# A change to a kernel

A Trainium2 kernel in raw Bass for eight cores. Each change is traced through the code before it is run; then its result is given, and at the end why.

## The inputs

From the reference program:

~~~python
kernel_name = 'mk_seq_preln_d1_jaxref_2048_c3ff24'
def setup_inputs(seed: int = 0):
    np.random.seed(seed)
    _w = jnp.asarray
    def _L0_attn_setup():
        import jax, jax.numpy as jnp
        import numpy as np
        EPS = 1e-06
        N_HEADS = 16
        D_NOPE = 128
        D_ROPE = 64
        def rmsnorm(x, g):
            xf = x.astype(jnp.float32)
            n = xf * jax.lax.rsqrt(jnp.mean(xf * xf, axis=-1, keepdims=True) + EPS)
            return n.astype(x.dtype) * g
        def rope(x):
            S, D = (x.shape[-2], x.shape[-1])
            freqs = 1.0 / 10000.0 ** (jnp.arange(0, D, 2, dtype=jnp.float32) / D)
            ang = jnp.arange(S, dtype=jnp.float32)[:, None] * freqs
            ang = jnp.repeat(ang, 2, axis=-1)
            cos, sin = (jnp.cos(ang), jnp.sin(ang))
            x2 = x.reshape(*x.shape[:-1], D // 2, 2)
            xr = jnp.stack([-x2[..., 1], x2[..., 0]], axis=-1).reshape(x.shape)
            return x * cos + xr * sin
        key = jax.random.key(seed)
        ks = jax.random.split(key, 9)
        def w(k, shape):
            return jax.random.normal(k, shape, dtype=jnp.float32) * shape[0] ** (-0.5)
        return {'x': jax.random.normal(ks[0], (2, 2048, 2048), dtype=jnp.float32), 'w_dq': w(ks[1], (2048, 512)), 'g_q': jnp.ones((512,), dtype=jnp.float32), 'w_uq': w(ks[2], (512, 3072)), 'w_dkv': w(ks[3], (2048, 512)), 'g_kv': jnp.ones((512,), dtype=jnp.float32), 'w_ukrope': w(ks[4], (2048, 64)), 'w_uv': w(ks[5], (512, 2048)), 'w_uknope': w(ks[6], (512, 2048)), 'w_o': w(ks[7], (2048, 2048))}
    _L0_attn_in = _L0_attn_setup()
    def _L0_ffn_setup():
        import jax, jax.numpy as jnp
        import numpy as np
        EPS = 1e-08
        def _quantize(w):
            gamma = jnp.mean(jnp.abs(w))
            return jnp.clip(jnp.round(w / (gamma + EPS)), -1.0, 1.0)
        def _bitlinear(x, w):
            return jnp.matmul(x, _quantize(w).T)
        key = jax.random.key(seed)
        k1, k2, k3, k4 = jax.random.split(key, 4)
        d, h = (2048, 5632)
        x = jax.random.normal(k1, (4, 2048, d), dtype=jnp.float32)
        w1 = jax.random.normal(k2, (h, d), dtype=jnp.float32)
        w2 = jax.random.normal(k3, (h, d), dtype=jnp.float32)
        w3 = jax.random.normal(k4, (d, h), dtype=jnp.float32)
        return {'x': x, 'w1': w1, 'w2': w2, 'w3': w3}
    _L0_ffn_in = _L0_ffn_setup()
    _d = {
        "L0_attn_x": _L0_attn_in["x"],
        "L0_attn_w_dq": _L0_attn_in["w_dq"],
        "L0_attn_g_q": _L0_attn_in["g_q"],
        "L0_attn_w_uq": _L0_attn_in["w_uq"],
        "L0_attn_w_dkv": _L0_attn_in["w_dkv"],
        "L0_attn_g_kv": _L0_attn_in["g_kv"],
        "L0_attn_w_ukrope": _L0_attn_in["w_ukrope"],
        "L0_attn_w_uv": _L0_attn_in["w_uv"],
        "L0_attn_w_uknope": _L0_attn_in["w_uknope"],
        "L0_attn_w_o": _L0_attn_in["w_o"],
        "L0_ffn_w1": _L0_ffn_in["w1"],
        "L0_ffn_w2": _L0_ffn_in["w2"],
        "L0_ffn_w3": _L0_ffn_in["w3"],
    }
    _x0 = _d["L0_attn_x"]
    _d["L0_attn_x"] = jax.random.normal(jax.random.fold_in(jax.random.key(seed), 1), (8, 2048, 2048), dtype=_x0.dtype)
    del _x0
    return _d
~~~

## The kernel

This version passes the check below. Parts that the changes do not touch are left out, as marked.

~~~python
from contextlib import ExitStack
import numpy as np
import ml_dtypes
import concourse.bass as bass
import concourse.mybir as mybir
from concourse.bass_utils import run_bass_kernel_spmd
F32 = mybir.dt.float32
BF16 = mybir.dt.bfloat16
AF = mybir.ActivationFunctionType
OP = mybir.AluOpType
AX = mybir.AxisListType
S, D, H, DN, DR, DQ, DKV, HD = 2048, 2048, 16, 128, 64, 512, 512, 5632
NT, KC, HC = S // 128, D // 128, HD // 128
NEG_MASK = -30000.0
QSCALE = float(1.0 / np.sqrt(np.float64(192.0)))
N_CORES = 8
NS = 8 * H
PW = 17 * 128
VW = 130
LW = 1088
TILES = [t for i in range(8) for t in (i, 15 - i)]
CHUNKS = [(m, r, h) for m in range(3) for r in range(HC) for h in range(2)]
ABS_LAT = 2
ABS_OUT = 4
_CACHE = {}
def _chunk_schedule():
# ... lines 27 to 31 left out
    for s in range(NS):
        h, i = divmod(s, 8)
        if h < 15 and i in (1, 2, 3, 5, 6, 7):
            att[s] = [c]
            c += 1
# ... lines 37 to 40 left out
LAT_ABS, ATT_ABS, OUT_ABS, N_EARLY = _chunk_schedule()
def _ffn_chunks():
    out, c = {}, N_EARLY
    for i in range(88):
        n = 2 if i % 5 == 4 else 1
        out[i] = [x for x in range(c, c + n) if x < len(CHUNKS)]
        c += n
    return out
FFN_ABS = _ffn_chunks()
def _b_slot(h, i):
    if h >= 15:
        return None
    if i in (0, 2):
        if h >= 12:
            return None
        return ("r", h // 4 + 1, 2 * (h % 4) + i // 2)
    j = {1: 0, 4: 1, 5: 2, 6: 3}.get(i)
    return None if j is None else ("v", h + 1, j)
def _a_slot(h, i):
    if h >= 15:
        return None
    return ("q" if i % 2 == 0 else "k", h + 1, i // 2)
# ... lines 63 to 76 left out
SA, SD = _slot_counts()
def _rope_index(key):
    return 8 * key[1] + key[2]
def build():
    nc = bass.Bass("TRN2", target_bir_lowering=False,
                   dynamic_dma_scratch_size=8192)
    x_hbm = nc.dram_tensor("x", [S, D], F32, kind="ExternalInput")
    wlat_hbm = nc.dram_tensor("w_lat", [128, KC * LW], F32,
                              kind="ExternalInput")
    gq_hbm = nc.dram_tensor("g_q", [128, DQ], F32, kind="ExternalInput")
    gkv_hbm = nc.dram_tensor("g_kv", [128, DKV], F32, kind="ExternalInput")
    wh_hbm = nc.dram_tensor("w_head", [H, 128, 4 * 384], F32,
                            kind="ExternalInput")
    wr_hbm = nc.dram_tensor("w_rope", [4, 128, 4 * 256], F32,
                            kind="ExternalInput")
    wo_hbm = nc.dram_tensor("w_o", [D, D], F32, kind="ExternalInput")
    w_hbm = [nc.dram_tensor(n, [HD, D], F32, kind="ExternalInput")
             for n in ("w1_p", "w2_p", "w3_p")]
    idn_hbm = nc.dram_tensor("idn", [128, 128], BF16, kind="ExternalInput")
    mask_hbm = nc.dram_tensor("maskd", [128, 128], BF16, kind="ExternalInput")
    qc_hbm = nc.dram_tensor("q_c", [128, S], F32, kind="ExternalInput")
    qs_hbm = nc.dram_tensor("q_s", [128, S], F32, kind="ExternalInput")
    kc_hbm = nc.dram_tensor("k_c", [128, NT * 32], F32, kind="ExternalInput")
    ks_hbm = nc.dram_tensor("k_s", [128, NT * 32], F32, kind="ExternalInput")
    y_hbm = nc.dram_tensor("y", [S, D], F32, kind="ExternalOutput")
    xnew_hbm = nc.dram_tensor("x_new", [S, D], F32, kind="Internal")
    gsum_hbm = nc.dram_tensor("gsum", [128], F32, kind="Internal")
    wt_hbm = [nc.dram_tensor(n, [HC, 128, D], BF16, kind="Internal")
              for n in ("w1qT", "w2qT", "w3qT")]
    def sem(name):
        return nc.alloc_semaphore(name=name)
    place = [nc.sbuf_base + (-nc.sbuf_base) % 32]
    def sb(name, cols, dt, at=None):
        size = cols * (4 if dt == F32 else 2)
        if at is None:
            at = place[0]
            place[0] = at + size + (-size) % 32
        t = nc.alloc_sbuf_tensor_at(name, [128, cols], dt, offset=at)
        return t, at
    BB, bb_at = sb("BB", NT * 2048, BF16)
    gpart, _ = sb("gpart", len(CHUNKS), F32)
    stat, _ = sb("stat", 256, F32)
    tcol, _ = sb("tcol", 8, F32)
    cst, _ = sb("cst", 4, F32)
    gb = [sb(f"gb{i}", 1024, F32)[0] for i in range(2)]
    ffn_at = place[0]
    idn_sb, _ = sb("idn_sb", 128, BF16)
    mask_sb, _ = sb("mask_sb", 128, BF16)
    onesr, _ = sb("onesr", 128, F32)
    krt, _ = sb("krt", 256, F32)
    main_at = place[0]
    L, _ = sb("L", 9 * 2048, BF16)
    cos_sb, cos_at = sb("cos_sb", 2048, F32)
    sin_sb, sin_at = sb("sin_sb", 2048, F32)
    qn, kn, qr, vv, hd_at = [], [], [], [], []
    for i in range(2):
        t, at = sb(f"qn{i}", 2048, BF16)
        qn.append(t)
        hd_at.append(at)
        kn.append(sb(f"kn{i}", 2048, BF16)[0])
        t, at = sb(f"qr{i}", 2048, BF16)
        qr.append(t)
        hd_at.append(at)
        vv.append(sb(f"v{i}", NT * VW, BF16)[0])
    epr, opr, eo_at = [], [], []
    for i in range(2):
        t, at = sb(f"epr{i}", 2048, BF16)
        epr.append(t)
        eo_at.append(at)
        t, at = sb(f"opr{i}", 2048, BF16)
        opr.append(t)
        eo_at.append(at)
    wh0, wh_at = sb("wh0", 1536, BF16)
    wh = [wh0, sb("wh1", 1536, BF16)[0]]
    wr = [sb(f"wr{i}", 1024, BF16)[0] for i in range(2)]
    rt = [sb(f"rt{i}", 512, F32)[0] for i in range(2)]
    P0, p_at = sb("P0", PW, BF16)
    P1, p1_at = sb("P1", PW, BF16)
    P2, p2_at = sb("P2", PW, BF16)
    P = [P0, P1, P2]
    PT = [sb(f"PT{i}", PW, BF16)[0] for i in range(3)]
    assert place[0] <= nc.sbuf_usable_end, place[0]
    wlat, _ = sb("wlat", KC * LW, BF16, at=bb_at)
    at = bb_at + KC * LW * 2
    xT = [sb(f"xT{i}", 2048, BF16, at=at + 4096 * i)[0] for i in range(3)]
    at += 3 * 4096
    lt = [sb(f"lt{i}", 2048, BF16, at=at + 4096 * i)[0] for i in range(2)]
    at += 2 * 4096
    tok = [sb(f"tok{i}", 1152, BF16, at=at + 2304 * i)[0] for i in range(3)]
    assert at + 3 * 2304 <= bb_at + NT * 4096
    xs = [sb(f"xs{i}", 2048, F32, at=p_at + 8192 * i)[0] for i in range(3)]
    ktc, _ = sb("ktc", 512, F32, at=hd_at[2])
    kts, _ = sb("kts", 512, F32, at=hd_at[2] + 2048)
    gq_sb, _ = sb("gq_sb", 512, F32, at=hd_at[2] + 4096)
    sq = [sb(f"sq{i}", 512, F32, at=hd_at[3] + 2048 * i)[0] for i in range(2)]
    gkv_sb, _ = sb("gkv_sb", 512, F32, at=hd_at[2] + 6144)
    wo_at = ([cos_at, cos_at + 4096, sin_at, sin_at + 4096]
             + eo_at[0:2]
             + [L_at for L_at in range(main_at, main_at + 8 * 4096, 4096)]
             + eo_at[2:4])
    wo = [sb(f"wo{k}", 2048, BF16, at=wo_at[k])[0] for k in range(KC)]
    xo = [sb(f"xo{i}", 2048, F32, at=hd_at[i])[0] for i in range(4)]
    ot = [sb(f"ot{i}", 2048, BF16, at=wh_at + 4096 * i)[0] for i in range(3)]
    lo = [sb("lo0", 2048, BF16, at=p2_at)[0], sb("lo1", 2048, BF16, at=p_at)[0]]
    ps = nc.alloc_psum_tensor("ps", [128, 4096], F32)
    PP, PO = 6 * 512, 7 * 512
    s_c, s_i = sem("const"), sem("init")
    with nc.Block("init") as blk:
        @blk.sync
        def _(e):
            e.dma_start(idn_sb[:, :], idn_hbm.ap()).then_inc(s_c, 16)
            e.dma_start(mask_sb[:, :], mask_hbm.ap()).then_inc(s_c, 16)
            e.dma_start(ktc[:, :], kc_hbm.ap()).then_inc(s_c, 16)
            e.dma_start(kts[:, :], ks_hbm.ap()).then_inc(s_c, 16)
            e.dma_start(gq_sb[:, :], gq_hbm.ap()).then_inc(s_c, 16)
            e.dma_start(gkv_sb[:, :], gkv_hbm.ap()).then_inc(s_c, 16)
            e.wait_ge(s_c, 96)
        @blk.vector
        def _(e):
            e.memset(onesr[:, :], 1.0)
            e.memset(cst[:, 0:1], 1e-5)
            e.memset(cst[:, 1:2], 1e-6)
            for i in range(2):
                e.memset(vv[i][:, :], 1.0)
    s_x = [sem(f"x{i}") for i in range(3)]
    s_xT = [sem(f"xT{i}") for i in range(3)]
    s_L = [sem(f"L{i}") for i in range(4)]
    s_wl = [sem(f"wl{i}") for i in range(4)]
    s_wh = [sem(f"wh{i}") for i in range(2)]
    s_wr = [sem(f"wr{i}") for i in range(2)]
    s_cs = sem("cossin")
    s_bn, s_sd, s_nm = sem("bn"), sem("sd"), sem("nm")
    s_lat, s_rs, s_tok = sem("lat"), sem("rs"), sem("tok")
    s_g = [sem(f"g{i}") for i in range(2)]
    s_ga = sem("ga")
    s_sa, s_sd2 = sem("slot_act"), sem("slot_dve")
    s_ea, s_ed, s_rp = sem("evac_act"), sem("evac_dve"), sem("rope")
    s_qr = [sem(f"qr{i}") for i in range(2)]
    s_sA, s_sB, s_sC = sem("scA"), sem("scB"), sem("scC")
    s_mn, s_mC = sem("maxAB"), sem("maxC")
    s_eA, s_eB, s_eC = sem("expA"), sem("expB"), sem("expC")
    s_pt = [sem(f"pt{i}") for i in range(3)]
    s_pv, s_oe = sem("pv"), sem("oe")
    s_wo = sem("wo")
    s_xo = [sem(f"xo{i}") for i in range(4)]
    s_ot = [sem(f"ot{i}") for i in range(3)]
    s_wp, s_ad, s_ob = sem("wp"), sem("ad"), sem("ob")
    s_os, s_on = sem("osd"), sem("on")
    s_xw = [sem(f"xw{i}") for i in range(4)]
    s_bb = [sem(f"bb{i}") for i in range(2)]
    def chunk_src(c):
        m, r, hf = CHUNKS[c]
        return w_hbm[m].ap()[r * 128:(r + 1) * 128,
                             hf * 1024:(hf + 1) * 1024]
    with nc.Block("main") as blk:
        @blk.sync
        def _(e):
            def xload(t):
                if t >= 3:
                    e.wait_ge(s_nm, t - 2)
                e.dma_start(xs[t % 3][:, :],
                            x_hbm.ap()[t * 128:(t + 1) * 128, :]
                            ).then_inc(s_x[t % 3], 16)
            def gload(c):
                if c >= 2:
                    e.wait_ge(s_ga, c - 1)
                e.dma_start(gb[c % 2][:, :], chunk_src(c)
                            ).then_inc(s_g[c % 2], 16)
            def ltrans(t):
                e.wait_ge(s_tok, t + 1)
                if t >= 4:
                    e.wait_ge(s_L[t % 4], 16 * (t // 4))
                e.dma_start_transpose(
                    L[:, :].rearrange("p (a b) -> p a b", b=2048)
                    [:, :, t * 128:(t + 1) * 128],
                    tok[t % 3][:, :]).then_inc(s_L[t % 4], 16)
            for t in range(3):
                xload(t)
            e.dma_start(cos_sb[:, :], qc_hbm.ap()).then_inc(s_cs, 16)
            e.dma_start(sin_sb[:, :], qs_hbm.ap()).then_inc(s_cs, 16)
            for c in LAT_ABS[0]:
                gload(c)
            for t in range(NT):
                e.wait_ge(s_nm, t + 1)
                if t >= 3:
                    e.wait_ge(s_lat, t - 2)
                e.dma_start_transpose(
                    xT[t % 3][:, :].rearrange("p (a b) -> p a b", b=128),
                    lt[t % 2][:, :]).then_inc(s_xT[t % 3], 16)
                if t + 3 < NT:
                    xload(t + 3)
                if t >= 2:
                    ltrans(t - 2)
                if t + 1 < NT:
                    for c in LAT_ABS[t + 1]:
                        gload(c)
            ltrans(NT - 2)
            ltrans(NT - 1)
            for c in ATT_ABS.get(0, []) + ATT_ABS.get(1, []):
                gload(c)
            def otrans(n):
                t = TILES[n]
                e.wait_ge(s_oe, 121 + n // 2)
                if n >= 3:
                    e.wait_ge(s_wp, 4 * (n - 2))
                e.dma_start_transpose(
                    ot[n % 3][:, :].rearrange("p (a b) -> p a b", b=128),
                    BB[:, t * 2048:(t + 1) * 2048]
                ).then_inc(s_ot[n % 3], 16)
            def xoload(n):
                t = TILES[n]
                if n >= 4:
                    e.wait_ge(s_xw[n % 4], 16 * (n // 4))
                e.dma_start(xo[n % 4][:, :],
                            x_hbm.ap()[t * 128:(t + 1) * 128, :]
                            ).then_inc(s_xo[n % 4], 16)
            for s in range(NS):
                e.wait_ge(s_eC, s + 1)
                if s >= 3:
                    e.wait_ge(s_pv, s - 2)
                e.dma_start_transpose(
                    PT[s % 3][:, :].rearrange("p (a b) -> p a b", b=128),
                    P[s % 3][:, :]).then_inc(s_pt[s % 3], 16)
                for c in ATT_ABS.get(s + 2, []):
                    gload(c)
                if s == 122:
                    e.wait_ge(s_sC, 120)
                    xoload(0)
                    e.wait_ge(s_pv, 120)
                    xoload(1)
                if s == 123:
                    e.wait_ge(s_sa, SA[("k", 15, 3)])
                    e.wait_ge(s_sd2, SD[("v", 15, 3)])
                if s >= 123 and s <= 125:
                    otrans(s - 123)
            xoload(2)
            e.wait_ge(s_pv, 128)
            xoload(3)
            for c in OUT_ABS[0][0:2]:
                gload(c)
            out_c = [c for n in range(14) for c in OUT_ABS[n]][2:]
            for n in range(NT):
                if n + 3 < NT:
                    otrans(n + 3)
                for c in out_c[4 * n:4 * n + 4]:
                    gload(c)
                t = TILES[n]
                e.wait_ge(s_ad, 4 * (n + 1))
                e.dma_start(xnew_hbm.ap()[t * 128:(t + 1) * 128, :],
                            xo[n % 4][:, :]).then_inc(s_xw[n % 4], 16)
                if n >= 1 and n + 3 < NT:
                    xoload(n + 3)
                e.wait_ge(s_on, n + 1)
                e.dma_start_transpose(
                    BB[:, t * 2048:(t + 1) * 2048]
                    .rearrange("p (a b) -> p a b", b=128),
                    lo[n % 2][:, :]).then_inc(s_bb[n % 2], 16)
            for i in range(4):
                e.wait_ge(s_xw[i], 64)
            for i in range(2):
                e.wait_ge(s_bb[i], 128)
        @blk.gpsimd
        def _(e):
            for q in range(4):
                e.dma_start(wlat[:, q * 4 * LW:(q + 1) * 4 * LW],
                            wlat_hbm.ap()[:, q * 4 * LW:(q + 1) * 4 * LW]
                            ).then_inc(s_wl[q], 16)
            def wrload(g):
                e.dma_start(wr[g % 2][:, :], wr_hbm.ap()[g, :, :]
                            ).then_inc(s_wr[g % 2], 16)
            def whload(h):
                e.dma_start(wh[h % 2][:, :], wh_hbm.ap()[h, :, :]
                            ).then_inc(s_wh[h % 2], 16)
            wrload(0)
            whload(0)
            wrload(1)
            whload(1)
            def rope(key):
                g, m = key[1], key[2]
                c = slice(m * 256, (m + 1) * 256)
                e.wait_ge(s_ed, SD[key])
                e.tensor_tensor(epr[g % 2][:, c], rt[0][:, 0:256],
                                rt[1][:, 256:512], op=OP.subtract)
                e.tensor_tensor(opr[g % 2][:, c], rt[0][:, 256:512],
                                rt[1][:, 0:256], op=OP.add
                                ).then_inc(s_rp, 1)
            def qassemble(h):
                g, hl = divmod(h, 4)
                r = slice(32 * hl, 32 * hl + 32)
                e.wait_ge(s_rp, 8 * (g + 1))
                if h >= 2:
                    e.wait_ge(s_sC, 8 * (h - 1))
                e.dma_start(qr[h % 2][0:32, :], epr[g % 2][r, :]
                            ).then_inc(s_qr[h % 2], 16)
                e.dma_start(qr[h % 2][32:64, :], opr[g % 2][r, :]
                            ).then_inc(s_qr[h % 2], 16)
                e.dma_start(qr[h % 2][64:96, :], epr[g % 2][r, :]
                            ).then_inc(s_qr[h % 2], 16)
                e.dma_start(qr[h % 2][96:128, :], opr[g % 2][r, :]
                            ).then_inc(s_qr[h % 2], 16)
            def woload(k):
                e.dma_start(wo[k][:, :],
                            wo_hbm.ap()[k * 128:(k + 1) * 128, :]
                            ).then_inc(s_wo, 16)
            for m in range(8):
                rope(("r", 0, m))
            qassemble(0)
            for h in range(H):
                if h + 2 < H:
                    e.wait_ge(s_sa, SA[("k", h, 3)])
                    e.wait_ge(s_sd2, SD[("v", h, 3)])
                    whload(h + 2)
                if h in (0, 4):
                    e.wait_ge(s_sd2, SD[("r", h // 4, 7)])
                    wrload(h // 4 + 2)
                if h < 12:
                    if h % 4 == 0 and h >= 4:
                        e.wait_ge(s_qr[1], 64 * (h // 2))
                    rope(_b_slot(h, 0))
                    rope(_b_slot(h, 2))
                elif h == 12:
                    e.wait_ge(s_ed, SD[("r", 3, 7)])
                    woload(0)
                    woload(1)
                elif h == 13:
                    woload(2)
                    woload(3)
                elif h == 14:
                    e.wait_ge(s_qr[1], 64 * 6)
                    woload(4)
                    woload(5)
                if h + 1 < H:
                    qassemble(h + 1)
            e.wait_ge(s_sa, SA[("k", 15, 3)])
            e.wait_ge(s_sd2, SD[("v", 15, 3)])
            for k in range(6, 14):
                woload(k)
            e.wait_ge(s_qr[1], 64 * 8)
            woload(14)
            woload(15)
        @blk.tensor
        def _(e):
            bank_free = {}
            def slot(key, bank):
                kind = key[0]
                c0 = bank * 512
                if kind == "r":
                    g, m = key[1], key[2]
                    e.wait_ge(s_wr[g % 2], 16 * (g // 2 + 1))
                    for half in range(2):
                        for kc in range(4):
                            ins = e.matmul(
                                ps[:, c0 + half * 256:c0 + half * 256 + 256],
                                wr[g % 2][:, kc * 256 + half * 128:
                                          kc * 256 + half * 128 + 128],
                                L[:, kc * 2048 + m * 256:
                                  kc * 2048 + (m + 1) * 256],
                                start=(kc == 0), stop=(kc == 3))
                    ins.then_inc(s_sd2, 1)
                    return
                h, j = key[1], key[2]
                w = wh[h % 2]
                e.wait_ge(s_wh[h % 2], 16 * (h // 2 + 1))
                if kind == "v":
                    for tl in range(4):
                        for kc in range(4):
                            c = (4 + kc) * 2048 + (4 * j + tl) * 128
                            ins = e.matmul(
                                ps[:, c0 + tl * 128:c0 + (tl + 1) * 128],
                                L[:, c:c + 128],
                                w[:, kc * 384 + 256:kc * 384 + 384],
                                start=(kc == 0), stop=(kc == 3))
                    ins.then_inc(s_sd2, 1)
                    return
                lo_ = 0 if kind == "q" else 1
                for kc in range(4):
                    c = (4 * lo_ + kc) * 2048 + j * 512
                    ins = e.matmul(
                        ps[:, c0:c0 + 512],
                        w[:, kc * 384 + lo_ * 128:kc * 384 + lo_ * 128 + 128],
                        L[:, c:c + 512], start=(kc == 0), stop=(kc == 3))
                ins.then_inc(s_sa, 1)
            def group(j):
                for i in range(4):
                    e.wait_ge(s_L[i], 16 * (j + 1))
                keys = [("r", 0, 2 * j), ("r", 0, 2 * j + 1), ("q", 0, j),
                        ("k", 0, j), ("v", 0, j)]
                for n, key in enumerate(keys):
                    bank = 6 + (5 * j + n) % 2
                    prev = bank_free.get(bank)
                    if prev is not None:
                        if prev[0] in ("q", "k"):
                            e.wait_ge(s_ea, SA[prev])
                        else:
                            e.wait_ge(s_ed, SD[prev])
                    slot(key, bank)
                    bank_free[bank] = key
            for t in range(NT):
                b0 = 1536 * (t % 2)
                e.wait_ge(s_xT[t % 3], 16 * (t // 3 + 1))
                if t >= 2:
                    e.wait_ge(s_tok, t - 1)
                for kc in range(KC):
                    if t == 0 and kc % 4 == 0:
                        e.wait_ge(s_wl[kc // 4], 16)
                    x_ = xT[t % 3][:, kc * 128:(kc + 1) * 128]
                    st, sp = (kc == 0), (kc == KC - 1)
                    e.matmul(ps[:, b0:b0 + 512], x_,
                             wlat[:, kc * LW:kc * LW + 512],
                             start=st, stop=sp)
                    e.matmul(ps[:, b0 + 512:b0 + 1024], x_,
                             wlat[:, kc * LW + 512:kc * LW + 1024],
                             start=st, stop=sp)
                    ins = e.matmul(ps[:, b0 + 1024:b0 + 1088], x_,
                                   wlat[:, kc * LW + 1024:kc * LW + 1088],
                                   start=st, stop=sp)
                ins.then_inc(s_lat, 1)
                if t in (6, 10):
                    group((t - 6) // 4)
            group(2)
            group(3)
            def scores(h, qi, k0, k1, col, done):
                hp = h % 2
                q0 = qi * 128
                diag = (k1 == qi + 1)
                spans = [(c, min(512, k1 * 128 - c))
                         for c in range(k0 * 128, k1 * 128, 512)]
                for c, n in spans:
                    o = col + c - k0 * 128
                    e.matmul(ps[:, o:o + n], qn[hp][:, q0:q0 + 128],
                             kn[hp][:, c:c + n], start=True, stop=False)
                for x, (c, n) in enumerate(spans):
                    o = col + c - k0 * 128
                    r = 64 * (x % 2)
                    ins = e.matmul(
                        ps[:, o:o + n], qr[hp][r:r + 64, q0:q0 + 128],
                        L[r:r + 64, 8 * 2048 + c:8 * 2048 + c + n],
                        start=False, stop=not (diag and x == len(spans) - 1))
                if diag:
                    o = col + (qi - k0) * 128
                    ins = e.matmul(ps[:, o:o + 128], idn_sb[:, :],
                                   mask_sb[:, :], start=False, stop=True)
                ins.then_inc(done, 1)
            def pv_small(s):
                h, i = divmod(s, 8)
                e.wait_ge(s_pt[s % 3], 16 * (s // 3 + 1))
                e.wait_ge(s_oe, s)
                if i == 0:
                    e.wait_ge(s_ed, SD[("v", h, 3)])
                for kt in range(i + 1):
                    e.matmul(ps[:, PO:PO + 129],
                             PT[s % 3][:, kt * 128:(kt + 1) * 128],
                             vv[h % 2][:, kt * VW:kt * VW + 129],
                             start=(kt == 0), stop=(kt == i))
            def pv_big(s):
                h, i = divmod(s, 8)
                for kt in range(16 - i):
                    b = i + 1 + kt
                    ins = e.matmul(ps[:, PO + 256:PO + 385],
                                   PT[s % 3][:, b * 128:(b + 1) * 128],
                                   vv[h % 2][:, kt * VW:kt * VW + 129],
                                   start=(kt == 0), stop=(kt == 15 - i))
                ins.then_inc(s_pv, 1)
            for s in range(NS):
                h, i = divmod(s, 8)
                if s == 0:
                    e.wait_ge(s_tok, NT)
                if i == 0:
                    e.wait_ge(s_ea, SA[("k", h, 3)])
                    e.wait_ge(s_qr[h % 2], 64 * (h // 2 + 1))
                if s > 0:
                    e.wait_ge(s_eA, s)
                scores(h, 15 - i, 0, 8, 0, s_sA)
                if s >= 2:
                    pv_small(s - 2)
                if s > 0:
                    e.wait_ge(s_eB, s)
                if i == 0 and h > 0:
                    e.wait_ge(s_ed, SD[("v", h, 3)])
                scores(h, 15 - i, 8, 16 - i, 1024, s_sB)
                if s > 0:
                    e.wait_ge(s_eC, s)
                if i == 4 and _b_slot(h, 2):
                    e.wait_ge(s_ed, SD[_b_slot(h, 2)])
                elif i == 4 and _b_slot(h, 1):
                    e.wait_ge(s_ed, SD[_b_slot(h, 1)])
                scores(h, i, 0, i + 1, 2048, s_sC)
                if _a_slot(h, i):
                    e.wait_ge(s_ea, SA[_a_slot(h, i)] - 1)
                    slot(_a_slot(h, i), 6)
                if s >= 2:
                    pv_big(s - 2)
                if _b_slot(h, i):
                    e.wait_ge(s_ed, SD[_b_slot(h, i)] - 1)
                    slot(_b_slot(h, i), 5 if i < 4 else 3)
            for n in range(NT):
                o0 = 2048 * (n % 2)
                e.wait_ge(s_ot[n % 3], 16 * (n // 3 + 1))
                if n == 0:
                    e.wait_ge(s_eB, NS)
                    e.wait_ge(s_wo, 16 * KC)
                if n == 1:
                    e.wait_ge(s_eC, NS)
                    e.wait_ge(s_oe, NS)
                for q in range(4):
                    if n >= 2:
                        e.wait_ge(s_ad, 4 * (n - 2) + q + 1)
                    for kc in range(KC):
                        ins = e.matmul(
                            ps[:, o0 + q * 512:o0 + (q + 1) * 512],
                            ot[n % 3][:, kc * 128:(kc + 1) * 128],
                            wo[kc][:, q * 512:(q + 1) * 512],
                            start=(kc == 0), stop=(kc == KC - 1))
                    ins.then_inc(s_wp, 1)
                if n == 0:
                    for s in (NS - 2, NS - 1):
                        pv_small(s)
                        pv_big(s)
        @blk.scalar
        def _(e):
            def absum(c):
                e.wait_ge(s_g[c % 2], 16 * (c // 2 + 1))
                e.activation(gb[c % 2][:, :], gb[c % 2][:, :], AF.Abs,
                             accum_out=gpart[:, c:c + 1]).then_inc(s_ga, 1)
            def evac(key, bank):
                kind, h, j = key
                e.wait_ge(s_sa, SA[key])
                dst = (qn if kind == "q" else kn)[h % 2]
                e.activation(dst[:, j * 512:(j + 1) * 512],
                             ps[:, bank * 512:(bank + 1) * 512], AF.Copy,
                             scale=QSCALE if kind == "q" else 1.0
                             ).then_inc(s_ea, 1)
            def lnsqrt(t):
                e.wait_ge(s_bn, t + 1)
                c = 32 + 2 * (t % 2)
                e.activation(stat[:, 36 + t % 2:37 + t % 2],
                             stat[:, c + 1:c + 2], AF.Sqrt,
                             bias=cst[:, 0:1]).then_inc(s_sd, 1)
            def rms(t):
                b0 = 1536 * (t % 2)
                c = 40 + 2 * (t % 2)
                e.wait_ge(s_lat, t + 1)
                for k in range(2):
                    e.activation(sq[k][:, :],
                                 ps[:, b0 + 512 * k:b0 + 512 * k + 512],
                                 AF.Square, accum_out=stat[:, c + k:c + k + 1])
                e.drain()
                e.activation(stat[:, c + 4:c + 6], stat[:, c:c + 2], AF.Sqrt,
                             scale=1.0 / 512.0, bias=cst[:, 1:2]
                             ).then_inc(s_rs, 1)
            def qk_group(j):
                evac(("q", 0, j), 6 + (5 * j + 2) % 2)
                evac(("k", 0, j), 6 + (5 * j + 3) % 2)
            lnsqrt(0)
            for t in range(NT + 2):
                if t + 1 < NT:
                    lnsqrt(t + 1)
                if t >= 2:
                    rms(t - 2)
                if t in (8, 12):
                    qk_group((t - 8) // 4)
                for c in LAT_ABS.get(t, []):
                    absum(c)
            qk_group(2)
            qk_group(3)
            for s in range(NS):
                h, i = divmod(s, 8)
                if _a_slot(h, i):
                    evac(_a_slot(h, i), 6)
                off = (i + 1) * 128
                nb = (8 - i) * 128
                p = P[s % 3]
                bias = stat[:, 4 + s % 2:5 + s % 2]
                e.wait_ge(s_mn, s + 1)
                if s >= 3:
                    e.wait_ge(s_pt[s % 3], 16 * (s // 3))
                e.activation(p[:, off:off + 1024], ps[:, 0:1024], AF.Exp,
                             bias=bias).then_inc(s_eA, 1)
                e.activation(p[:, off + 1024:off + 1024 + nb],
                             ps[:, 1024:1024 + nb], AF.Exp,
                             bias=bias).then_inc(s_eB, 1)
                e.wait_ge(s_mC, s + 1)
                e.activation(p[:, 0:off], ps[:, 2048:2048 + off], AF.Exp,
                             bias=stat[:, 6 + s % 2:7 + s % 2]
                             ).then_inc(s_eC, 1)
                for c in ATT_ABS.get(s, []):
                    absum(c)
            for n in range(NT):
                e.wait_ge(s_ob, n + 1)
                c = 60 + 2 * (n % 2)
                e.activation(stat[:, 64 + n % 2:65 + n % 2],
                             stat[:, c + 1:c + 2], AF.Sqrt,
                             bias=cst[:, 0:1]).then_inc(s_os, 1)
                for c in OUT_ABS.get(n, []):
                    absum(c)
        @blk.vector
        def _(e):
            def stats(t):
                e.wait_ge(s_x[t % 3], 16 * (t // 3 + 1))
                for k in range(4):
                    b = 160 + 24 * (t % 2) + 6 * k
                    e.bn_stats(stat[:, b:b + 6],
                               xs[t % 3][:, k * 512:(k + 1) * 512])
                e.drain()
                c = 32 + 2 * (t % 2)
                b = 160 + 24 * (t % 2)
                e.bn_aggr(stat[:, c:c + 2], stat[:, b:b + 24]
                          ).then_inc(s_bn, 1)
            def norm(t):
                c = 32 + 2 * (t % 2)
                e.wait_ge(s_sd, t + 1)
                rc = stat[:, 38 + t % 2:39 + t % 2]
                e.reciprocal(rc, stat[:, 36 + t % 2:37 + t % 2])
                if t >= 2:
                    e.wait_ge(s_xT[(t - 2) % 3], 16 * ((t - 2) // 3 + 1))
                e.drain()
                e.tensor_scalar(lt[t % 2][:, :], xs[t % 3][:, :],
                                stat[:, c:c + 1], rc,
                                op0=OP.subtract, op1=OP.mult
                                ).then_inc(s_nm, 1)
# ... lines 697 to 736 left out
            def evac(key, bank):
# ... lines 738 to 750 left out
                if n >= 1:
                    e.wait_ge(s_rp, n)
                b2 = b.rearrange("p (a b) -> p a b", b=256)
                for t_, tab in ((rt[0], cos_sb), (rt[1], sin_sb)):
                    ins = e.tensor_tensor(
                        t_[:, :].rearrange("p (a b) -> p a b", b=256), b2,
                        tab[:, m * 256:(m + 1) * 256].unsqueeze(1)
                        .to_broadcast([128, 2, 256]), op=OP.mult)
                ins.then_inc(s_ed, 1)
            def rv_group(j):
                evac(("r", 0, 2 * j), 6 + (5 * j) % 2)
                evac(("r", 0, 2 * j + 1), 6 + (5 * j + 1) % 2)
                evac(("v", 0, j), 6 + (5 * j + 4) % 2)
# ... lines 764 to 812 left out
            def outadd(n):
                e.wait_ge(s_xo[n % 4], 16 * (n // 4 + 1))
                o0 = 2048 * (n % 2)
                for q in range(4):
                    c = slice(q * 512, (q + 1) * 512)
                    e.wait_ge(s_wp, 4 * n + q + 1)
                    e.tensor_tensor(xo[n % 4][:, c],
                                    ps[:, o0 + q * 512:o0 + (q + 1) * 512],
                                    xo[n % 4][:, c], op=OP.add
                                    ).then_inc(s_ad, 1)
# ... lines 823 to 856 left out
        def _(e):
            for m in range(2):
                e.reduce_sum(stat[:, m:m + 1], gpart[:, 88 * m:88 * m + 88],
                             axis=AX.X)
            e.drain().then_inc(s_g1, 1)
            e.wait_ge(s_g2, 1)
            for sg in range(2):
                f = 1.0 if sg == 0 else -1.0
                e.tensor_scalar(tcol[:, 3 * sg:3 * sg + 2], ps[:, 0:2],
                                f * 0.5 / (HD * D), f * 5e-9,
                                op0=OP.mult, op1=OP.add)
        @blk.tensor
        def _(e):
            e.wait_ge(s_g1, 1)
            e.matmul(ps[:, 0:2], onesr[:, :], stat[:, 0:2], start=True,
                     stop=True).then_inc(s_g2, 1)
# ... lines 873 to 875 left out
FT, NP = 1024, 2
NSTG, NWQ = 3, 4
NI = 132
def _emit_ffn(nc, BB, ffn_at, gpart, gb, tcol, stat, ps, w_hbm, wt_hbm,
              xnew_hbm, y_hbm, gsum_hbm, chunk_src):
    def sem(name):
        return nc.alloc_semaphore(name="f_" + name)
# ... lines 883 to 889 left out
    def src_of(i):
        return (i % 2, i // 2) if i < 88 else (2, i - 88)
# ... lines 892 to 897 left out
    def sb(name, cols, dt):
        size = cols * (4 if dt == F32 else 2)
        t = nc.alloc_sbuf_tensor_at(name, [128, cols], dt, offset=place[0])
        place[0] += size
        return t
    with ExitStack() as ctx:
# ... lines 904 to 911 left out
        BT = BB[:, :].rearrange("p (t c) -> p t c", c=2048)
        sg = [dump[:, 0:1024], dump[:, 1024:2048]]
        def px(m, c):
            return pf[2 * (c % 2) + m]
        def pu(tl):
            return pf[tl // 2][:, (tl % 2) * 512:(tl % 2) * 512 + 512]
        def xslot(R, tl):
            c = ((R % 2) * 8 + tl) * 1024
            return BB[:, c:c + 1024].bitcast(F32)
        with nc.Block("ffn") as blk:
            @blk.sync
            def _(e):
                def spill(i):
                    m, b = src_of(i)
                    e.wait_ge(s_wq, i + 1)
                    e.dma_start(wt_hbm[m].ap()[b, :, :],
                                wq[i % NWQ][:, :]).then_inc(s_sp[i % NWQ], 16)
# ... lines 929 to 954 left out
                def xload(R):
                    p, r = divmod(R, 4)
                    if R == 0:
                        e.wait_ge(s_pe, 88)
                    if R >= 2:
                        e.wait_ge(s_y[R % 2], 128 * (R // 2))
                    for tl in range(8):
                        t0 = p * FT + tl * 128
                        e.dma_start(
                            xslot(R, tl),
                            xnew_hbm.ap()[t0:t0 + 128, r * 512:(r + 1) * 512]
                        ).then_inc(s_xn[R % 2], 16)
# ... lines 967 to 985 left out
            def _(e):
                def sigmoid(C):
                    e.wait_ge(s_pe, (C // HC) * NI + 2 * (C % HC) + 1)
                    if C >= 2:
                        e.wait_ge(s_h, C - 1)
                    e.activation(sg[C % 2], px(0, C)[:, :], AF.Sigmoid,
                                 scale=0.5).then_inc(s_sig, 1)
                for i in range(NI):
# ... lines 994 to 1004 left out
                    e.activation(Bs[:, :], stg[i % NSTG][:, :], AF.Sign,
                                 bias=tcol[:, m:m + 1]).then_inc(s_sgn, 1)
                    if i >= 3 and i % 2 == 1 and (i - 3) // 2 < HC:
                        sigmoid((i - 3) // 2)
                for c in range(HC):
                    sigmoid(HC + c)
            @blk.vector
            def _(e):
                def hmul(C):
                    c = C % HC
                    e.wait_ge(s_sig, C + 1)
                    e.wait_ge(s_pe, (C // HC) * NI + 2 * c + 2)
                    e.tensor_tensor(h_sb[:, c * FT:(c + 1) * FT], sg[C % 2],
                                    px(1, C)[:, :], op=OP.mult
                                    ).then_inc(s_h, 1)
                def wadd(i):
                    e.wait_ge(s_sgn, i + 1)
                    e.tensor_tensor(wq[i % NWQ][:, :], wq[i % NWQ][:, :],
                                    Bs[:, :], op=OP.add).then_inc(s_wq, 1)
                def evac(R):
                    p, r = divmod(R, 4)
                    e.wait_ge(s_xn[R % 2], 128 * (R // 2 + 1))
                    for tl in range(8):
                        if tl < 7:
                            e.wait_ge(s_u, 7 * R + tl + 1)
                        else:
                            e.wait_ge(s_pe, NI * p + 88 + 11 * (r + 1))
                        e.scalar_tensor_tensor(
                            xslot(R, tl), pu(tl), 0.25, xslot(R, tl),
                            op0=OP.mult, op1=OP.add).then_inc(s_ov, 1)
                def absum(c):
                    e.wait_ge(s_g[(c - first) % 2],
                              16 * ((c - first) // 2 + 1))
                    e.tensor_reduce(gpart[:, c:c + 1], gb[c % 2][:, :],
                                    axis=AX.X, op=OP.add,
                                    apply_absolute_value=True
                                    ).then_inc(s_gv, 1)
                def third_threshold():
                    e.wait_ge(s_gd[1], 16)
                    e.reduce_sum(stat[:, 3:4], trep[:, :], axis=AX.X)
                    e.drain()
                    for sgn in range(2):
                        f = 1.0 if sgn == 0 else -1.0
                        ins = e.tensor_scalar(
                            tcol[:, 3 * sgn + 2:3 * sgn + 3], stat[:, 3:4],
                            f * 0.5 / (HD * D), f * 5e-9,
                            op0=OP.mult, op1=OP.add)
                    ins.then_inc(s_t3, 1)
                for i in range(NI):
                    wadd(i)
# ... lines 1055 to 1060 left out
                    if i == last_abs + 3:
                        third_threshold()
                    if i >= 4 and i % 2 == 0 and (i - 4) // 2 < HC:
                        hmul((i - 4) // 2)
                    if i >= 88 + 11 + 2 and (i - 88 - 2) % 11 == 0:
                        evac((i - 88 - 2) // 11 - 1)
                evac(3)
# ... lines 1068 to 1072 left out
            def _(e):
                def ready(p, i):
                    if p == 0:
                        e.wait_ge(s_wq, i + 1)
                    else:
                        e.wait_ge(s_l2[i % NWQ], 16 * (i // NWQ + 1))
                for p in range(NP):
                    for i in range(88):
                        c, m = divmod(i, 2)
                        C = p * HC + c
                        ready(p, i)
                        if p == 1 and c < 2:
                            e.wait_ge(s_ov, 24 + 4 * c + 2 * m + 2)
                        if m == 0 and C >= 2:
                            e.wait_ge(s_sig, C - 1)
                        if m == 1 and C >= 2:
                            e.wait_ge(s_h, C - 1)
                        w = wq[i % NWQ]
                        for kc in range(KC):
                            for hf in range(2):
                                t0 = p * FT + hf * 512
                                ins = e.matmul(
                                    px(m, c)[:, hf * 512:(hf + 1) * 512]
                                    .rearrange("p (a b) -> p a b", b=128),
# ... lines 1097 to 1099 left out
                                    start=(kc == 0), stop=(kc == KC - 1))
                        ins.then_inc(s_pe, 1)
                    for i in range(88, NI):
                        r, q = divmod(i - 88, 11)
                        R = 4 * p + r
# ... lines 1105 to 1108 left out
                        for tl in range(8):
                            if q == 0 and r == 0 and tl in (0, 4):
                                e.wait_ge(s_h, HC * (p + 1) - (1 if tl == 0 else 0))
                            if q == 0 and r > 0:
                                e.wait_ge(s_ov, 8 * (R - 1) + tl + 1)
                            for ci in range(4):
                                c = 4 * q + ci
                                ins = e.matmul(
                                    pu(tl),
                                    h_sb[:, c * FT + tl * 128:
                                         c * FT + (tl + 1) * 128],
                                    w[:, ci * 512:(ci + 1) * 512],
                                    start=(c == 0), stop=(c == HC - 1))
                            if q == 10 and tl < 7:
                                ins.then_inc(s_u, 1)
                        ins.then_inc(s_pe, 1)
def _prep_consts():
    i32 = np.arange(32)
# ... lines 1127 to 1129 left out
    for nm, v in (("c", np.cos(ang)), ("s", np.sin(ang))):
        out["q_" + nm] = np.ascontiguousarray(
            np.tile((v * QSCALE).astype(np.float32), (4, 1)))
# ... lines 1133 to 1139 left out
def _by_partition(w, cols):
    return w.reshape(-1, 128, cols).transpose(1, 0, 2).reshape(128, -1)
def _head_blocks(wuq, wukn, wuv):
    out = []
    for h in range(H):
        w = np.concatenate([wuq[:, 192 * h:192 * h + 128],
                            wukn[:, 128 * h:128 * h + 128],
                            wuv[:, 128 * h:128 * h + 128]], axis=1)
        out.append(_by_partition(w, 384))
    return np.ascontiguousarray(np.stack(out))
def _rope_blocks(wuq):
    out = []
    for g in range(4):
        cols = [192 * (4 * g + hl) + 128 + 2 * i + eo
                for eo in range(2) for hl in range(4) for i in range(32)]
        out.append(_by_partition(wuq[:, cols], 256))
    return np.ascontiguousarray(np.stack(out))
def _up_blocks(w):
    w = np.asarray(w, np.float32).reshape(HC, 128, KC, 128)
    return np.ascontiguousarray(w.transpose(0, 3, 2, 1)).reshape(HD, D)
def _down_blocks(w):
    w = np.asarray(w, np.float32).reshape(4, 512, 11, 4, 128)
    return np.ascontiguousarray(w.transpose(0, 2, 4, 3, 1)).reshape(HD, D)
# ... lines 1163 to 1200 left out
~~~

## The check

Each version is built for the chip and then run in the instruction-level simulator with its race detector on. The run must end, and the outputs must be finite and agree with the reference within bounds. A version can fail by a data race, a semaphore race, a deadlock, NaN or inf, wrong values, a read of memory that it has not written, or a refusal by the build. The simulator fills memory that was never written with NaN and refuses most reads of bytes that still belong to an earlier tile.

## Change 1, to the kernel above

~~~diff
--- before.py
+++ after.py
@@ -211,7 +211,7 @@
     s_ga = sem("ga")
     s_sa, s_sd2 = sem("slot_act"), sem("slot_dve")
     s_ea, s_ed, s_rp = sem("evac_act"), sem("evac_dve"), sem("rope")
-    s_qr = [sem(f"qr{i}") for i in range(2)]
+    s_qr = sem("qr")
     s_sA, s_sB, s_sC = sem("scA"), sem("scB"), sem("scC")
     s_mn, s_mC = sem("maxAB"), sem("maxC")
     s_eA, s_eB, s_eC = sem("expA"), sem("expB"), sem("expC")
@@ -354,26 +354,28 @@
             def rope(key):
                 g, m = key[1], key[2]
                 c = slice(m * 256, (m + 1) * 256)
+                ropes[0] += 1
+                if ropes[1]:
+                    e.wait_ge(s_qr, ropes[1])
                 e.wait_ge(s_ed, SD[key])
                 e.tensor_tensor(epr[g % 2][:, c], rt[0][:, 0:256],
                                 rt[1][:, 256:512], op=OP.subtract)
                 e.tensor_tensor(opr[g % 2][:, c], rt[0][:, 256:512],
                                 rt[1][:, 0:256], op=OP.add
                                 ).then_inc(s_rp, 1)
+            ropes = [0, 0]
             def qassemble(h):
                 g, hl = divmod(h, 4)
                 r = slice(32 * hl, 32 * hl + 32)
-                e.wait_ge(s_rp, 8 * (g + 1))
+                ropes[1] = 4 * h + 4
+                e.wait_ge(s_rp, ropes[0])
                 if h >= 2:
                     e.wait_ge(s_sC, 8 * (h - 1))
-                e.dma_start(qr[h % 2][0:32, :], epr[g % 2][r, :]
-                            ).then_inc(s_qr[h % 2], 16)
-                e.dma_start(qr[h % 2][32:64, :], opr[g % 2][r, :]
-                            ).then_inc(s_qr[h % 2], 16)
-                e.dma_start(qr[h % 2][64:96, :], epr[g % 2][r, :]
-                            ).then_inc(s_qr[h % 2], 16)
-                e.dma_start(qr[h % 2][96:128, :], opr[g % 2][r, :]
-                            ).then_inc(s_qr[h % 2], 16)
+                for n, (d, src) in enumerate(((0, epr), (32, opr),
+                                              (64, epr), (96, opr))):
+                    e.wait_ge(s_qr, 4 * h + n)
+                    e.tensor_copy(qr[h % 2][d:d + 32, :], src[g % 2][r, :]
+                                  ).then_inc(s_qr, 1)
             def woload(k):
                 e.dma_start(wo[k][:, :],
                             wo_hbm.ap()[k * 128:(k + 1) * 128, :]
@@ -391,9 +393,13 @@
                     wrload(h // 4 + 2)
                 if h < 12:
                     if h % 4 == 0 and h >= 4:
-                        e.wait_ge(s_qr[1], 64 * (h // 2))
+                        e.wait_ge(s_qr, 4 * h)
                     rope(_b_slot(h, 0))
+                    if h % 4 != 3:
+                        qassemble(h + 1)
                     rope(_b_slot(h, 2))
+                    if h % 4 == 3:
+                        qassemble(h + 1)
                 elif h == 12:
                     e.wait_ge(s_ed, SD[("r", 3, 7)])
                     woload(0)
@@ -402,16 +408,16 @@
                     woload(2)
                     woload(3)
                 elif h == 14:
-                    e.wait_ge(s_qr[1], 64 * 6)
+                    e.wait_ge(s_qr, 48)
                     woload(4)
                     woload(5)
-                if h + 1 < H:
+                if h >= 12 and h + 1 < H:
                     qassemble(h + 1)
             e.wait_ge(s_sa, SA[("k", 15, 3)])
             e.wait_ge(s_sd2, SD[("v", 15, 3)])
             for k in range(6, 14):
                 woload(k)
-            e.wait_ge(s_qr[1], 64 * 8)
+            e.wait_ge(s_qr, 64)
             woload(14)
             woload(15)
         @blk.tensor
@@ -543,7 +549,7 @@
                     e.wait_ge(s_tok, NT)
                 if i == 0:
                     e.wait_ge(s_ea, SA[("k", h, 3)])
-                    e.wait_ge(s_qr[h % 2], 64 * (h // 2 + 1))
+                    e.wait_ge(s_qr, 4 * (h + 1))
                 if s > 0:
                     e.wait_ge(s_eA, s)
                 scores(h, 15 - i, 0, 8, 0, s_sA)
~~~

### Trace

1. Hunks in diff order.
   - `s_qr` becomes one semaphore instead of two.
   - `rope` gains a counter `ropes[0]` and a wait `s_qr >= ropes[1]`.
   - `qassemble(h)` waits `s_rp >= ropes[0]` and replaces four DMAs, each adding 16, with four Pool `tensor_copy` calls, each adding 1. They read `epr`/`opr[g % 2]` and write `qr[h % 2]`.
   - In the head loop for `h < 12`, the assembly of `h+1` moves between the two ropes, except where `h % 4 == 3`. The reuse wait becomes `4 * h`.
   - The waits before `woload(4)` and `woload(14)` become 48 and 64.
   - PE waits `s_qr >= 4 * (h + 1)` at `i == 0`.

2. Names. `ropes = [0, 0]` is assigned after `def rope` but before the first call, `rope(("r", 0, m))`, so the closure finds it. Every printed `s_qr` use takes the plain semaphore. The omitted parts of the DVE code (`evac`, `oevac`, `outnorm`) cannot be checked for `s_qr`; nothing printed there uses it.

3. Counter values. Each copy n of head h first waits `s_qr >= 4*h + n`, then adds 1.
   - Head 0: waits 0, 1, 2, 3; ends at 4.
   - Head 7: waits 28 to 31; ends at 32.
   - Head 15: waits 60 to 63; ends at 64.

   Heads are assembled in order 0 to 15, once each: the `h < 12` branch covers 1 to 12, and `if h >= 12 and h + 1 < H` covers 13 to 15. Could two increments meet one wait? Only Pool increments, and each increment starts after its predecessor has been counted. A value of 4(h+1) therefore means exactly heads 0 to h are complete, which leaves no semaphore race here.

4. Are the rope results ready at assembly? `ropes[0]` is 8 before `qassemble(0)`. Head 0 issues `rope(("r",1,0))`, giving 9, and `qassemble(1)` waits for 9, one more than group 0 needs. At h=3 both ropes run first: 8 + 2·4 = 16, and `qassemble(4)` reads group 1, whose eight ropes are numbers 9 to 16. At h=11 the count is 32, and group 3 is complete for head 12. Heads 13 to 15 wait for 32 again. The Trainium skill's GPSIMD page warns that consecutive Pool instructions do not order the Q7 cores, and a copy reading partitions 0-31 into 96-127 crosses cores. The `s_rp` wait supplies the needed order: its increment sits on the second `tensor_tensor` of each rope.
   The first `tensor_tensor` of a rope carries no increment of its own. Does `s_rp` cover it? That page says each core takes instruction N+1 only after its own share of N, and the second instruction completes when all eight cores finish, so its count covers the first as well.

5. Reverse hazard: can a rope overwrite `epr` that a copy still reads? Every rope after head h's assembly waits `s_qr >= 4*h + 4`, since `ropes[1]` is set in `qassemble`. The first rope of h=4 writes `epr[0]` for group 2; readers were heads 0 to 3, and both `wait_ge(s_qr, 16)` and the latest `ropes[1]`, 20 after head 4's assembly in h=3, cover them. At h=8 it writes `epr[1]`, with waits of 32 and 36 covering heads 4 to 7. Within h=1, `rope(("r",1,3))` writes `epr[1]` while head 2's copies read `epr[0]`, and it waits for 12 anyway.

6. Destination `qr`. Head h overwrites the buffer of head h-2; the wait is `s_sC >= 8*(h-1)`. For h=2 that is 8, so all of head 0's slots have finished `scores C`; A and B were earlier on PE, and the skill says matmuls complete in program order. For h=15 it is 112, where head 13 ends. First writes have no PE reader, but `qr1` shares bytes with `sq[0]` and `sq[1]` through `hd_at[3]`, so moving `qassemble(1)` earlier needs a check. It still follows `rope(_b_slot(0, 0))`, which waits for the DVE evacuation of a slot that PE issues at s=0, after `wait_ge(s_tok, NT)`. Token production follows the RMS step, whose `s_rs` increment comes after the Square writes and `e.drain()`. The DVE part of that chain is unprinted, but all sixteen token counts stand in front of the slot. The alias is closed by that chain.

7. Deadlock from the move? `qassemble(h+1)` waits `s_sC >= 8h`, now ahead of `rope(_b_slot(h, 2))`. The preceding `rope(_b_slot(h, 0))` already requires the slot issued at s=8h after its C scores, so `s_sC` is at 8h+1 by issue order on PE. PE at i=4 waits for the DVE evacuation of the slot from i=2; that evacuation waits on `s_rp` for the rope of i=0, issued before the assembly. PE at head h+1 waits for 4(h+2), which depends only on this assembly. For h%4==3 the assembly follows the rope of i=2, whose evacuation PE itself awaited at i=4. No cycle forms. Start-up: eight ropes need groups 0 to 3, which PE runs before the head loop, and `qassemble(0)` needs no score count.

8. Reuse by `wo`. `woload(4)` and `woload(5)` overwrite `epr0`/`opr0` through `eo_at[0:2]`; the last readers are heads 8 to 11, and 48 = 4·12. `woload(14)` and `woload(15)` overwrite `epr1`/`opr1`; heads 12 to 15 end at 64. `xo[1]` covers `qr0` and is loaded after `s_sC` 120, beyond head 14. `xo[3]` covers `qr1` and waits `s_pv` 128. Both sit behind PE reads that waited on the copies.

9. Operands. Copies are bf16 to bf16, [32, 2048], in SBUF, with starts 0, 32, 64 or 96 on both sides. The partition step lies in dim 0. Is a Pool copy between differing start partitions legal? The skill says core k owns its own 16 partitions for ordinary compute, but states no rule against operands with different quadrant starts; its VectorE hang clause concerns two inputs of a Vector instruction. A copy has one input. This remains the least supported point. Values: rows 0-31 and 64-95 receive `epr`, 32-63 and 96-127 `opr`, as before.

10. Weighing. The riskiest access is the cross-partition read of `epr` by the Pool copy; `e.wait_ge(s_rp, ropes[0])` closes its ordering, and the `ropes[1]` wait closes the reverse. Residual doubt rests on operand legality across quadrants and on unprinted lines. The forecast is a pass.

Verdict before the run: it passes the check (chance of passing: 85 in 100).

### Result

The version passed the check. It also gave the right result on a Trainium2 chip.

## Why change 1 passed

A near version failed with a data race:

~~~text
RaceCondition: Serialization hazard (Pool instruction with Q7 core 2 reading SBUF partitions 32-47 then Pool instruction with Q7 core 0 reading SBUF partitions 32-47): the earlier instruction is Pool instruction #36 and engine Pool is only synchronized with Pool instructions through #32 when the current instruction issues; two Q7 cores both reading, or both writing, the same 16 SBUF partitions at the same time can corrupt data and hang the Pool engine (seen on trn2 hardware). Make the Pool engine wait for the earlier instruction's completion before it issues the current one.
Earlier instruction:
[cut]
~~~

From that version to this one (the hunks that bear on the fault; 4 others are left out):

~~~diff
--- before.py
+++ after.py
@@ -355,4 +355,7 @@
                 g, m = key[1], key[2]
                 c = slice(m * 256, (m + 1) * 256)
+                ropes[0] += 1
+                if ropes[1]:
+                    e.wait_ge(s_qr, ropes[1])
                 e.wait_ge(s_ed, SD[key])
                 e.tensor_tensor(epr[g % 2][:, c], rt[0][:, 0:256],
@@ -361,15 +364,17 @@
                                 rt[1][:, 0:256], op=OP.add
                                 ).then_inc(s_rp, 1)
+            ropes = [0, 0]
             def qassemble(h):
                 g, hl = divmod(h, 4)
                 r = slice(32 * hl, 32 * hl + 32)
-                e.wait_ge(s_rp, 8 * (g + 1))
+                ropes[1] = 4 * h + 4
+                e.wait_ge(s_rp, ropes[0])
                 if h >= 2:
                     e.wait_ge(s_sC, 8 * (h - 1))
-                for d in (0, 64):
-                    e.tensor_copy(qr[h % 2][d:d + 32, :], epr[g % 2][r, :])
-                    ins = e.tensor_copy(qr[h % 2][d + 32:d + 64, :],
-                                        opr[g % 2][r, :])
-                ins.then_inc(s_qr, 1)
+                for n, (d, src) in enumerate(((0, epr), (32, opr),
+                                              (64, epr), (96, opr))):
+                    e.wait_ge(s_qr, 4 * h + n)
+                    e.tensor_copy(qr[h % 2][d:d + 32, :], src[g % 2][r, :]
+                                  ).then_inc(s_qr, 1)
             def woload(k):
                 e.dma_start(wo[k][:, :],
~~~

The riskiest point is Pool running a rope and then a copy with no wait for that rope in between. The rule comes from the message: two Q7 cores that both read, or both write, the same 16 SBUF partitions at the same time can corrupt data and hang the Pool engine. Cores are counted from the operand's start partition.

`rope` uses all 128 partitions, so its core 2 reads 32-47. The sources of the copies in `qassemble(1)` start at partition 32, so their core 0 reads 32-47.

In the near version `qassemble(1)` waited for `8 * (g + 1)`, which is 8. `rope(("r", 1, 0))` had just been issued and is the ninth, so nothing held the copy behind it. The message does not name the source lines, but core 2 then core 0 fits this rope followed by a copy of a head with `hl == 1`. The numbers leave head 1: `qassemble(5)` waits for 16 ropes, which with the copies of heads 0 to 3 make 48 Pool instructions, so #36 is behind that wait.

The passing version waits `e.wait_ge(s_rp, ropes[0])`, here 9, and the increment sits on the rope's second `tensor_tensor`. For copies followed by a rope, `e.wait_ge(s_qr, ropes[1])` is the guard, for example 8 after head 1. What removing only that wait gives is not run. The run also gave the right result on a chip.

The trace in hindsight. The forecast was right. Step 4 decided it by finding that `qassemble(1)` waits for 9, but it took this as "one more than group 0 needs" and ordered the data only. The ninth rope matters because its cores meet the copy's on the same partitions.

Step 4 is false in "a copy reading partitions 0-31 into 96-127 crosses cores": counted from each operand's start, cores 0 and 1 do both.

Step 5 names the `ropes[1]` wait, for overwriting only. Steps 6 and 7 rest partly on left-out DVE lines. The pass settles step 9's doubt about differing start partitions for these copies.

To carry over. When DMAs become Pool compute instructions on partition slices, count Q7 cores from each operand's start partition. Check that Pool waits between neighbours whose different cores read, or write, the same 16 partitions, even where no data passes between them.
